# A change to a kernel

A Trainium2 kernel in raw Bass. Each change is traced through the code before it is run; then its result is given, and at the end why.

## The inputs

From the reference program:

~~~python
kernel_name = 'mk_decoder_preln_d1_seqx_r4_3ccc3a'
~~~

The reference program's inputs, by name, type and shape:

~~~text
x: float32 [16, 128, 1024]
ctx_4096: float32 [16, 128, 1024]
L0_attn_w_q_down: float32 [1024, 384]
L0_attn_w_q_up_nope: float32 [384, 4096]
L0_attn_w_q_up_rope: float32 [384, 2048]
L0_attn_w_kv_down: float32 [1024, 128]
L0_attn_w_k_rope: float32 [1024, 64]
L0_attn_w_uk: float32 [4096, 128]
L0_attn_w_uv: float32 [4096, 128]
L0_attn_w_out: float32 [4096, 1024]
L0_ffn_k0: bool [1024, 1024]
L0_ffn_s0: float32 []
L0_ffn_k1: bool [1024, 1024]
L0_ffn_s1: float32 []
L0_ffn_k2: bool [1024, 1024]
L0_ffn_s2: float32 []
~~~

## The kernel

This version passes the check below. Parts that the changes do not touch are left out, as marked.

~~~python
from contextlib import ExitStack
import numpy as np
import concourse.bass as bass
from concourse import mybir
F32 = mybir.dt.float32
F32R = mybir.dt.float32r
BF16 = mybir.dt.bfloat16
U8 = mybir.dt.uint8
I32 = mybir.dt.int32
ACT = mybir.ActivationFunctionType
ALU = mybir.AluOpType
AX_X = mybir.AxisListType.X
P = 128
BATCHES, SEQ, D = 16, 128, 1024
TOKENS = BATCHES * SEQ
KT = D // P
HEADS, QL, KVL, DN, DR, DV = 32, 384, 128, 128, 64, 128
QT = QL // P
HALF = DR // 2
QUAD = P // HALF
QUADS = HEADS // QUAD
PAIR = 2
PAIRS = HEADS // PAIR
CH = 512
CHUNKS = TOKENS // CH
BPC = CH // SEQ
GROUPS = 2
CPG = CHUNKS // GROUPS
BPG = BATCHES // GROUPS
# ... lines 30 to 32 left out
HEAD_W = QL + KVL + KVL + D
CQ_HI, CQ_LO = 0, QT * CH
KT_HI, KT_LO = 2 * QT * CH, 2 * QT * CH + CH
KV_HI, KV_LO = KT_LO + CH, KT_LO + 2 * CH
KR_HI, KR_LO = KT_LO + 3 * CH, KT_LO + 4 * CH
PACK = KR_LO + CH
def as_f32(ap):
    return ap.bitcast(F32)
# ... lines 41 to 44 left out
def project(nc, x, w_down, consts, tok_d):
    WC = 5 * P
    ctx = ExitStack()
    with ctx:
# ... lines 49 to 52 left out
        def sem(name):
            return ctx.enter_context(nc.semaphore(name))
# ... lines 55 to 57 left out
        ident = sb("pj_ident", [P, P])
# ... lines 59 to 76 left out
        w_in, const_in, x_in = sem("pj_w_in"), sem("pj_const_in"), sem("pj_x_in")
# ... lines 78 to 86 left out
        x_chunks = x.rearrange("(c b p) d -> c p b d", c=CHUNKS, p=P)
        block = ctx.enter_context(nc.Block())
        @block.sync
        def _(sp):
            sp.dma_start(ident[:], consts["ident"]).then_inc(const_in, 16)
            sp.dma_start(k_tab[:], consts["k_tab"]).then_inc(const_in, 16)
            sp.dma_start(xin[:], x_chunks[0]).then_inc(x_in, 16)
            sp.dma_start(w_raw[:], w_down).then_inc(w_in, 16)
            def store(c):
# ... lines 96 to 98 left out
                sp.dma_start(tok_d[c], as_f32(pack[:])).then_inc(stored, 16)
            with sp.Fori(0, CHUNKS - 1) as c:
                sp.wait_ge(hn_ready, BPC * (c + 1))
                sp.dma_start(xin[:], x_chunks[c + 1]).then_inc(x_in, 16)
                store(c)
            store(CHUNKS - 1)
            sp.wait_ge(stored, 16 * CHUNKS)
        @block.gpsimd
        def _(pool):
            pool.memset(as_f32(pack[DR:P, KR_LO:KR_LO + CH]), 0.0).then_inc(zeroed, 1)
        @block.scalar
        def _(act):
# ... lines 111 to 116 left out
            def chunk(c, last):
# ... lines 118 to 136 left out
                act.activation(pack[:, KV_HI:KV_HI + CH], kv_turned[:], ACT.Copy).then_inc(kv_hi, 1)
                act.wait_ge(rot_ready, c + 1)
                act.activation(pack[0:DR, KR_HI:KR_HI + CH], k_rot[:], ACT.Copy)
                act.activation(pack[DR:P, KR_HI:KR_HI + CH], k_rot[:], ACT.Copy).then_inc(kr_hi, 1)
# ... lines 141 to 144 left out
        def _(dve):
            def normalise(c):
# ... lines 147 to 163 left out
            dve.tensor_tensor(w_lo[:], w_raw[:], as_f32(w_hi[:]), ALU.subtract).then_inc(w_lo_done, 1)
            def chunk(c, last):
                for z in range(2 * BPC):
                    t, half = z // 2, z % 2
                    dve.wait_ge(turn_hi, 2 * BPC * c + z + 1)
                    at = (slice(None), slice(half * 4, half * 4 + 4), slice(t * P, (t + 1) * P))
                    dve.tensor_tensor(hT_lo[at], turned[z % 2][:].rearrange("p (k s) -> p k s", k=4),
                                      as_f32(hT_hi[at]), ALU.subtract).then_inc(turn_lo, 1)
# ... lines 172 to 184 left out
                dve.tensor_tensor(pack[:, KV_LO:KV_LO + CH], kv_turned[:],
                                  as_f32(pack[:, KV_HI:KV_HI + CH]), ALU.subtract).then_inc(kv_lo, 1)
# ... lines 187 to 192 left out
                dve.wait_ge(const_in, 32)
# ... lines 194 to 196 left out
                dve.tensor_tensor(k_rot[:], k_cos[:], k_sin[:], ALU.add).then_inc(rot_ready, 1)
                dve.wait_ge(rot_ready, c + 1)
                dve.wait_ge(kr_hi, c + 1)
                dve.tensor_tensor(pack[0:DR, KR_LO:KR_LO + CH], k_rot[:],
                                  as_f32(pack[0:DR, KR_HI:KR_HI + CH]), ALU.subtract).then_inc(kr_lo, 1)
# ... lines 202 to 205 left out
        def _(pe):
            pe.wait_ge(const_in, 32)
# ... lines 208 to 241 left out
def absorb(nc, w_heads, w_rope, wabs_d, wvo_d, wqr_d):
    ctx = ExitStack()
    with ctx:
        def sb(name, shape, dt=F32):
            return ctx.enter_context(nc.sbuf_tensor(name, shape, dt))
        def sem(name):
            return ctx.enter_context(nc.semaphore(name))
        UK, UV, OUT = QL, QL + KVL, QL + 2 * KVL
        raw = [sb(f"ab_raw{i}", [P, PAIR, HEAD_W]) for i in range(2)]
        hi = [sb(f"ab_hi{i}", [P, PAIR, HEAD_W], F32R) for i in range(2)]
        lo = [sb(f"ab_lo{i}", [P, PAIR, HEAD_W], F32R) for i in range(2)]
# ... lines 253 to 255 left out
        rope = sb("ab_rope", [P, 2, QT, 2, P], F32R)
# ... lines 257 to 259 left out
        rope_in, rope_hi, rope_lo, rope_out = (sem(f"ab_rope_{n}") for n in ("in", "hi", "lo", "out"))
# ... lines 261 to 267 left out
        def _(sp):
            with sp.Fori(0, QUADS) as q:
                sp.wait_ge(rope_lo, q)
# ... lines 271 to 275 left out
        def _(pool):
            with pool.Fori(0, QUADS) as q:
                pool.wait_ge(rope_lo, q + 1)
                pool.dma_start(wqr_d[q], as_f32(rope[:])).then_inc(rope_out, 16)
                for i in range(PPQ):
                    pool.wait_ge(abs_lo, PAIR * (PPQ * q + i + 1))
                    pool.dma_start(wabs_d[PPQ * q + i], as_f32(wabs[i][:])).then_inc(out_done[i], 16)
                    pool.wait_ge(vo_lo, 2 * PAIR * (PPQ * q + i + 1))
                    pool.dma_start(wvo_d[PPQ * q + i], as_f32(wvo[i][:])).then_inc(out_done[i], 16)
            pool.wait_ge(rope_out, 16 * QUADS)
            for i in range(PPQ):
                pool.wait_ge(out_done[i], 32 * QUADS)
        @block.scalar
        def _(act):
            with act.Fori(0, QUADS) as q:
                act.wait_ge(rope_in, 16 * (q + 1))
                act.wait_ge(rope_out, 16 * q)
                act.activation(rope[:, 0], rope_raw[:], ACT.Copy).then_inc(rope_hi, 1)
                for i in range(PPQ):
                    act.wait_ge(raw_in[i], 16 * (q + 1))
                    act.wait_ge(vo_ready, 2 * PAIR * PPQ * q)
                    act.activation(hi[i][:], raw[i][:], ACT.Copy).then_inc(split_hi, 1)
# ... lines 298 to 309 left out
        def _(dve):
            with dve.Fori(0, QUADS) as q:
                dve.wait_ge(rope_hi, q + 1)
                dve.tensor_tensor(rope[:, 1], rope_raw[:], as_f32(rope[:, 0]), ALU.subtract).then_inc(rope_lo, 1)
                for i in range(PPQ):
                    dve.wait_ge(split_hi, PPQ * q + i + 1)
                    dve.tensor_tensor(lo[i][:], raw[i][:], as_f32(hi[i][:]), ALU.subtract).then_inc(split_lo, 1)
                for i in range(PPQ):
                    for h in range(PAIR):
# ... lines 319 to 321 left out
                        dve.tensor_tensor(wabs[i][:, 1, :, cols], abs_bank[h][:],
                                          as_f32(wabs[i][:, 0, :, cols]), ALU.subtract).then_inc(abs_lo, 1)
                        for c in range(2):
                            cols = slice(c * CH, (c + 1) * CH)
                            dve.wait_ge(vo_hi, 2 * (PAIR * PPQ * q + n) + c + 1)
                            dve.tensor_tensor(wvo[i][:, 1, h, cols], vo_bank[2 * h + c][:],
                                              as_f32(wvo[i][:, 0, h, cols]), ALU.subtract).then_inc(vo_lo, 1)
        @block.tensor
        def _(pe):
            with pe.Fori(0, QUADS) as q:
                for i in range(PPQ):
                    pe.wait_ge(split_lo, PPQ * q + i + 1)
                    for h in range(PAIR):
# ... lines 335 to 341 left out
                        for k in range(QT):
                            ins = three_passes(pe, abs_bank[h][:, k, :],
                                               hi[i][:, h, k * P:(k + 1) * P], lo[i][:, h, k * P:(k + 1) * P],
                                               hi[i][:, h, UK:UV], lo[i][:, h, UK:UV], True, True)
                        ins.then_inc(abs_ready, 1)
                        for c in range(2):
                            cols = slice(OUT + c * CH, OUT + (c + 1) * CH)
                            ins = three_passes(pe, vo_bank[2 * h + c][:], hi[i][:, h, UV:OUT], lo[i][:, h, UV:OUT],
                                               hi[i][:, h, cols], lo[i][:, h, cols], True, True)
                            ins.then_inc(vo_ready, 1)
# ... lines 352 to 358 stand in the diff
            return ctx.enter_context(nc.sbuf_tensor(name, shape, dt))
        def bank(name):
            return ctx.enter_context(nc.psum_tensor(name, [P, CH], F32))
        def sem(name):
            return ctx.enter_context(nc.semaphore(name))
        tok = sb("at_tok", [P, CPG, PACK], F32R)
        acc = sb("at_acc", [P, BPG, D])
# ... lines 366 to 369 left out
        qrope = [sb(f"at_qrope{c}", [P, QUAD, CH], F32R) for c in range(CPG)]
# ... lines 371 to 380 left out
        ident = sb("at_ident", [P, P])
        ident_b = sb("at_ident_b", [P, P], BF16)
        mask = sb("at_mask", [P, SEQ])
        mask_b = sb("at_mask_b", [P, SEQ], BF16)
        cos = sb("at_cos", [P, SEQ])
        sin = sb("at_sin", [P, SEQ])
        qbank = [bank(f"at_qbank{i}") for i in range(2)]
# ... lines 388 to 394 stand in the diff
        qrope_in = [sem(f"at_qrope_in{c}") for c in range(CPG)]
        const_cast = sem("at_const_cast")
        ql_mm, ql_hi, ql_lo = sem("at_ql_mm"), sem("at_ql_hi"), sem("at_ql_lo")
        rope_mm, rope_cs, rope_sum = sem("at_rope_mm"), sem("at_rope_cs"), sem("at_rope_sum")
        rope_hi, rope_lo = sem("at_rope_hi"), sem("at_rope_lo")
        score_ready, max_ready, exp_ready = sem("at_score_ready"), sem("at_max_ready"), sem("at_exp_ready")
        rsum_ready, probs_ready = sem("at_rsum_ready"), sem("at_probs_ready")
        turn_ready, pT_hi_done, pT_lo_done = sem("at_turn_ready"), sem("at_pT_hi_done"), sem("at_pT_lo_done")
        value_ready, val_hi_done, val_lo_done = (sem(f"at_{n}") for n in ("value_ready", "val_hi_done", "val_lo_done"))
        out_ready = sem("at_out_ready")
        added = sem("at_added")
        def batch_cols(s, bl):
            b = 2 * (s % 2) + bl
# ... lines 408 to 507 stand in the diff
                          start=True, stop=False)
                for bl in range(2):
                    cols = batch_cols(s, bl)
                    def key(part):
                        return tok[:, c, part + cols.start:part + cols.stop]
                    for h in range(PAIR):
                        j = bl * PAIR + h
# ... lines 515 to 518 left out
                        pe.matmul(out, q_hi, key(KT_HI), start=False, stop=False)
                        pe.matmul(out, q_hi, key(KT_LO), start=False, stop=False)
                        pe.matmul(out, q_lo, key(KT_HI), start=False, stop=False)
                        pe.matmul(out, q_rope, key(KR_HI), start=False, stop=False)
                        ins = pe.matmul(out, q_rope, key(KR_LO), start=False, stop=last)
                ins.then_inc(score_ready, 1)
            def turn(m, s):
                pe.wait_ge(probs_ready, STEPS * m + s + 1)
# ... lines 527 to 534 stand in the diff
                    at = slice(bl * PAIR * SEQ, (bl + 1) * PAIR * SEQ)
                    ins = three_passes(pe, value[:, at], tok[:, c, KV_HI + cols.start:KV_HI + cols.stop],
                                       tok[:, c, KV_LO + cols.start:KV_LO + cols.stop],
                                       pT_hi[:, at], pT_lo[:, at], True, True)
                ins.then_inc(value_ready, 1)
            def output(m, s, bl):
                pair, _ = place(s)
                if bl == 0:
                    pe.wait_ge(val_lo_done, STEPS * m + s + 1)
                    pe.wait_ge(wvo_in[pair], 16 * (m + 1))
                for n in range(2):
                    pe.wait_ge(added, 4 * (STEPS * m + s) + 2 * bl + n + 1)
                    for h in range(PAIR):
                        at = slice((bl * PAIR + h) * SEQ, (bl * PAIR + h + 1) * SEQ)
                        cols = slice(n * CH, (n + 1) * CH)
                        ins = three_passes(pe, outb[n][:], val_hi[s % 2][:, at], val_lo[s % 2][:, at],
# ... lines 551 to 583 stand in the diff
            act.activation(ident_b[:], ident[:], ACT.Copy).then_inc(const_cast, 1)
            act.activation(mask_b[:], mask[:], ACT.Copy).then_inc(const_cast, 1)
# ... lines 586 to 597 stand in the diff
            def exps(m, s):
                i = s % 2
                act.wait_ge(max_ready, STEPS * m + s + 1)
                for j in range(PARTS):
                    ins = act.activation(probs[i][:, j, :], score[i][:, j * SEQ:(j + 1) * SEQ], ACT.Exp,
                                         bias=nmax[i][:, j:j + 1], accum_out=sums[i][:, j:j + 1])
                ins.then_inc(exp_ready, 1)
            def turn(m, s):
                act.wait_ge(turn_ready, STEPS * m + s + 1)
                act.activation(pT_hi[:], turned[:], ACT.Copy).then_inc(pT_hi_done, 1)
# ... lines 608 to 636 stand in the diff
                i = s % 2
# ... lines 638 to 665 stand in the diff
            dve.wait_ge(const_in, 64)
            def latent(m, u, h, n):
# ... lines 668 to 677 stand in the diff
                                             table[:].unsqueeze(1).to_broadcast([P, BPC, SEQ]), ALU.mult)
                times(0, 0, cos)
                times(1, 1, sin)
                times(2, 0, sin)
                times(3, 1, cos).then_inc(rope_cs, 1)
            def largest(m, s):
                i = s % 2
                dve.wait_ge(score_ready, STEPS * m + s + 1)
                dve.tensor_reduce(nmax[i][:], score[i][:].rearrange("p (j t) -> p j t", j=PARTS), AX_X, ALU.max,
                                  negate=True).then_inc(max_ready, 1)
            def recip(m, s):
                i = s % 2
                dve.wait_ge(exp_ready, STEPS * m + s + 1)
                dve.reciprocal(rsum[i][:], sums[i][:]).then_inc(rsum_ready, 1)
            def turn(m, s):
                dve.wait_ge(pT_hi_done, STEPS * m + s + 1)
                dve.tensor_tensor(pT_lo[:], turned[:], as_f32(pT_hi[:]), ALU.subtract).then_inc(pT_lo_done, 1)
            def values(m, s):
# ... lines 696 to 738 stand in the diff
    with ctx:
        def sb(name, shape, dt=F32):
            return ctx.enter_context(nc.sbuf_tensor(name, shape, dt))
        def many(n, name, shape, dt=F32):
            return [sb(f"{name}{i}", shape, dt) for i in range(n)]
        def banks(name, n=2):
            return [ctx.enter_context(nc.psum_tensor(f"{name}{i}", [P, CH], F32)) for i in range(n)]
        def sem(name):
            return ctx.enter_context(nc.semaphore(name))
# ... lines 748 to 766 left out
        ident = sb("cr_ident", [P, P])
        turned, score, out = banks("cr_turned"), banks("cr_score"), banks("cr_out")
        pT = banks("cr_pT", 1)[0]
        const_in, power_set = sem("cr_const_in"), sem("cr_power_set")
# ... lines 771 to 773 left out
        names = ("mv_done", "var_done", "rstd_done", "hn_ready", "turn_ready", "turn_hi", "turn_lo",
                 "ctx_hi_done", "ctx_lo_done", "score_ready", "max_ready", "exp_ready", "rtotal_ready", "pT_ready",
                 "pT_hi_done", "pT_lo_done", "out_ready")
        s = {n: sem(f"cr_{n}") for n in names}
        summed = sem("cr_summed")
        x1_b = x1_d.rearrange("(b p) d -> b p d", p=P)
        x2_b = x2_d.rearrange("(b p) d -> b p d", p=P)
        block = ctx.enter_context(nc.Block())
        def batches(eng, opening, turn):
            opening()
            with eng.Fori(0, BATCHES // SETS - 1) as n:
                for i in range(SETS):
                    turn(SETS * n + i, i, n, SETS)
            for i in range(SETS):
                turn(BATCHES - SETS + i, i, BATCHES // SETS - 1, SETS - 1 - i)
        @block.sync
        def _(sp):
            sp.sem_inc(x2_out[SETS - 1], 16)
            def load_x(b, i):
                sp.dma_start(xt[i][:], x1_b[b]).then_inc(x_in[i], 16)
            def load_context(b, i):
                sp.dma_start(ctx_raw[i][:], context[b]).then_inc(c_in[i], 16)
            def opening():
                load_x(0, 0)
                load_context(0, 0)
                sp.dma_start(ident[:], consts["ident"]).then_inc(const_in, 16)
                for b in range(1, SETS):
                    if b < SETS - 1:
                        load_x(b, b)
                    if b < 2:
                        load_context(b, b)
                for b in range(2, SETS):
                    sp.wait_ge(s["ctx_lo_done"], 2 * (b - 1))
                    load_context(b, b % 2)
            def turn(b, i, n, follow):
                if follow >= SETS - 1:
                    sp.wait_ge(x2_out[(i - 1) % SETS], 16 * (n + 1))
                    load_x(b + SETS - 1, (i - 1) % SETS)
                sp.wait_ge(summed, 2 * (b + 1) + 2)
                sp.dma_start(x2_b[b], xt[i][:]).then_inc(x2_out[i], 16)
                if follow >= SETS:
                    sp.wait_ge(s["ctx_lo_done"], 2 * (b + 3))
                    load_context(b + SETS, i % 2)
            batches(sp, opening, turn)
# ... lines 818 to 820 left out
        def _(pool):
            pool.memset(power[:], -0.5).then_inc(power_set, 1)
            pool.wait_ge(power_set, 1)
            def prepare(b, i):
                pool.wait_ge(s["var_done"], b + 1)
                pool.tensor_tensor(rstd[i % 2][:], var[i % 2][:], power[:], ALU.pow).then_inc(s["rstd_done"], 1)
                for part, (lo, hi) in enumerate(CUT):
                    pool.wait_ge(s["ctx_hi_done"], 2 * b + part + 1)
                    pool.tensor_tensor(ctx_lo[i][:, lo:hi], ctx_raw[i % 2][:, lo:hi], as_f32(ctx_hi[i][:, lo:hi]),
                                       ALU.subtract).then_inc(s["ctx_lo_done"], 1)
            def opening():
                prepare(0, 0)
                prepare(1, 1)
            def turn(b, i, n, follow):
                if follow >= 2:
                    prepare(b + 2, (i + 2) % SETS)
            batches(pool, opening, turn)
        @block.scalar
        def _(act):
# ... lines 840 to 849 left out
            def opening():
                cut(0, 0, 1)
                turn_hi(0, 0)
                cut(1, 1, 1)
            def turn(b, i, n, follow):
                act.wait_ge(s["max_ready"], b + 1)
                act.activation(probs[i % 2][:], score[i % 2][:, 0:SEQ], ACT.Exp, bias=nmax[i % 2][:, 0:1],
                               accum_out=total[i % 2][:, 0:1]).then_inc(s["exp_ready"], 1)
                if follow >= 1:
                    turn_hi(b + 1, (i + 1) % 2)
                act.wait_ge(s["pT_ready"], b + 1)
                act.activation(pT_hi[i % 2][:], pT[:, 0:SEQ], ACT.Copy).then_inc(s["pT_hi_done"], 1)
                if follow >= 2:
                    cut(b + 2, (i + 2) % SETS, 2 * n + i // 2 + 2)
            batches(act, opening, turn)
        @block.vector
        def _(dve):
            dve.sem_inc(summed, 2)
            def moments(b, i, n):
# ... lines 869 to 874 left out
                dve.tensor_scalar(var[i % 2][:], mv[i % 2][:, 1:2], EPS, None, ALU.add).then_inc(s["var_done"], 1)
            def normalise(b, i):
                dve.wait_ge(s["rstd_done"], b + 1)
                dve.tensor_scalar(hn[i % 2][:], xt[i][:], mv[i % 2][:, 0:1], rstd[i % 2][:, 0:1],
                                  ALU.subtract, ALU.mult).then_inc(s["hn_ready"], 1)
            def turn_lo(b, i):
                for half in range(2):
                    ks = slice(half * 4, half * 4 + 4)
                    dve.wait_ge(s["turn_hi"], 2 * b + half + 1)
                    dve.tensor_tensor(qT_lo[i][:, ks, :], turned[half][:].rearrange("p (k s) -> p k s", k=4),
                                      as_f32(qT_hi[i][:, ks, :]), ALU.subtract).then_inc(s["turn_lo"], 1)
            def largest(b, i):
                dve.wait_ge(s["score_ready"], b + 1)
                dve.tensor_reduce(nmax[i][:], score[i][:, 0:SEQ], AX_X, ALU.max, negate=True).then_inc(s["max_ready"], 1)
            def opening():
                moments(0, 0, 1)
                normalise(0, 0)
                moments(1, 1, 1)
                turn_lo(0, 0)
                normalise(1, 1)
                largest(0, 0)
            def turn(b, i, n, follow):
# ... lines 897 to 910 left out
                for c in range(2):
                    cols = slice(c * CH, (c + 1) * CH)
                    dve.wait_ge(s["out_ready"], 2 * b + c + 1)
                    dve.scalar_tensor_tensor(out=xt[i][:, cols], in0=out[c][:], scalar=rtotal[i % 2][:, 0:1],
                                             in1=xt[i][:, cols], op0=ALU.mult, op1=ALU.add).then_inc(summed, 1)
            batches(dve, opening, turn)
        @block.tensor
        def _(pe):
            pe.wait_ge(const_in, 16)
# ... lines 920 to 928 left out
            def scores(b, i):
                pe.wait_ge(s["turn_lo"], 2 * (b + 1))
                pe.wait_ge(s["ctx_lo_done"], 2 * b + 1)
                for k in range(KT):
                    cols = slice(D + k * P, D + (k + 1) * P)
                    ins = three_passes(pe, score[i % 2][:, 0:SEQ], qT_hi[i % 2][:, k, :], qT_lo[i % 2][:, k, :],
                                       ctx_hi[i][:, cols], ctx_lo[i][:, cols], k == 0, k == KT - 1)
                ins.then_inc(s["score_ready"], 1)
            def opening():
                turn_hn(0, 0, None)
                scores(0, 0)
            def turn(b, i, n, follow):
                if follow >= 1:
                    turn_hn(b + 1, (i + 1) % 2, 2 * b + 1)
                pe.wait_ge(s["exp_ready"], b + 1)
                pe.transpose(pT[:, 0:SEQ], probs[i % 2][:], ident[:]).then_inc(s["pT_ready"], 1)
                if follow >= 1:
                    scores(b + 1, (i + 1) % SETS)
                pe.wait_ge(s["pT_lo_done"], b + 1)
                pe.wait_ge(s["ctx_lo_done"], 2 * (b + 1))
                for c in range(2):
                    cols = slice(c * CH, (c + 1) * CH)
                    pe.wait_ge(summed, 2 * b + c + 1)
                    three_passes(pe, out[c][:], pT_hi[i % 2][:], pT_lo[i % 2][:], ctx_hi[i][:, cols],
                                 ctx_lo[i][:, cols], True, True).then_inc(s["out_ready"], 1)
            batches(pe, opening, turn)
def feed(nc, x2_d, signs, scales, consts, out_d):
# ... lines 956 to 958 left out
    with ctx:
# ... lines 960 to 963 left out
        def sem(name):
            return ctx.enter_context(nc.semaphore(name))
# ... lines 966 to 976 left out
        ident = sb("ff_ident", [P, P])
# ... lines 978 to 984 left out
        const_in, power_set = sem("ff_const_in"), sem("ff_power_set")
# ... lines 986 to 1002 left out
        def _(sp):
            sp.dma_start(xt[0][:], x2_c[0]).then_inc(x_in[0], 16)
            for to, name in ((ident, "ident"), (sign_mul, "sign_mul"), (sign_add, "sign_add")):
                sp.dma_start(to[:], consts[name]).then_inc(const_in, 16)
            sp.dma_start(scale[:], scales).then_inc(const_in, 16)
# ... lines 1008 to 1024 left out
            for i in range(2):
                sp.wait_ge(y_out[i], 16 * (CHUNKS // 2))
        @block.gpsimd
        def _(pool):
# ... lines 1029 to 1034 left out
            pool.wait_ge(const_in, 64)
# ... lines 1036 to 1042 left out
        def _(act):
            def turn(c, i, t):
                for half in range(2):
                    act.wait_ge(s["turn_ready"], 2 * BPC * c + 2 * t + half + 1)
                    act.activation(act_hi[i][:, half * 4:half * 4 + 4, t * P:(t + 1) * P],
                                   turned[half][:].rearrange("p (k s) -> p k s", k=4), ACT.Copy).then_inc(s["turn_hi"], 1)
            def hidden(c, i, layer):
                to = act_hi[1 - i] if layer == 0 else act_hi[i]
                for m in range(KT):
# ... lines 1052 to 1058 left out
                    act.activation(to[:, m, :], hid[:, m % 2, :], ACT.Copy).then_inc(s["hid_hi"], 1)
# ... lines 1060 to 1065 left out
            act.wait_ge(const_in, 64)
# ... lines 1067 to 1076 left out
        def _(dve):
            def moments(c, i, n):
# ... lines 1079 to 1087 left out
                dve.tensor_scalar(var[:], mv[:, :, 1], EPS, None, ALU.add).then_inc(s["var_done"], 1)
            def normalise(c, i, t):
                if t == 0:
                    dve.wait_ge(s["rstd_done"], c + 1)
                dve.tensor_scalar(hn[:, t % 2, :], xt[i][:, t, :], mv[:, t, 0:1], rstd[:, t:t + 1],
                                  ALU.subtract, ALU.mult).then_inc(s["hn_ready"], 1)
            def turn(c, i, t):
                for half in range(2):
                    at = (slice(None), slice(half * 4, half * 4 + 4), slice(t * P, (t + 1) * P))
                    dve.wait_ge(s["turn_hi"], 2 * BPC * c + 2 * t + half + 1)
                    dve.tensor_tensor(act_lo[i][at], turned[half][:].rearrange("p (k s) -> p k s", k=4),
                                      as_f32(act_hi[i][at]), ALU.subtract).then_inc(s["turn_lo"], 1)
            def hidden(c, i, layer):
                at = 1 - i if layer == 0 else i
# ... lines 1102 to 1137 left out
        def _(pe):
            def turn(c, i, t):
                pe.wait_ge(s["hn_ready"], BPC * c + t + 1)
                for half in range(2):
                    if t:
                        pe.wait_ge(s["turn_lo"], 2 * BPC * c + 2 * (t - 1) + half + 1)
                    for j in range(4):
                        k = half * 4 + j
                        ins = pe.transpose(turned[half][:, j * P:(j + 1) * P], hn[:, t % 2, k * P:(k + 1) * P], ident[:])
                    ins.then_inc(s["turn_ready"], 1)
            def hidden(c, i, layer):
                at = i if layer == 0 else 1 - i
# ... lines 1150 to 1187 left out
def build(nc, a, out):
    def scratch(name, shape):
        return nc.dram_tensor(name, shape, F32, kind="Internal").ap()
    tok_d = scratch("tok_d", [CHUNKS, P, PACK])
# ... lines 1192 to 1194 left out
    x1_d = scratch("x1_d", [TOKENS, D])
# ... lines 1196 to 1201 left out
def constants():
# ... lines 1203 to 1208 left out
    cos, sin = np.cos(angle).astype(np.float32), np.sin(angle).astype(np.float32)
# ... lines 1210 to 1212 left out
    return {
        "ident": np.eye(P, dtype=np.float32),
        "mask": np.where(np.tril(np.ones((SEQ, SEQ), bool)), 0, MASKED).astype(np.float32),
        "cos": np.tile(cos, (QUAD, 1)),
        "sin": np.tile(sin, (QUAD, 1)),
# ... lines 1218 to 1253 left out
~~~

## The check

Each version is built for the chip and then run in the instruction-level simulator with its race detector on. The run must end, and the outputs must be finite and agree with the reference within bounds. A version can fail by a data race, a semaphore race, a deadlock, NaN or inf, wrong values, a read of memory that it has not written, or a refusal by the build. The simulator fills memory that was never written with NaN and refuses most reads of bytes that still belong to an earlier tile.

## Change 1, to the kernel above

~~~diff
--- before.py
+++ after.py
@@ -352,7 +352,8 @@
 def attend(nc, x, tok_d, wabs_d, wvo_d, wqr_d, consts, x1_d):
     STEPS, UNITS, ROPES = 8, 4, CPG
     PARTS = 2 * PAIR
-    USE = [0, 1, 2, 3, 4, 7, 8, 11]
+    ROPE_CHUNK = {2: 0, 4: 1}
+    USE = [0, 1, 2, 5, 6, 9, 10, 11]
     ctx = ExitStack()
     with ctx:
         def sb(name, shape, dt=F32):
@@ -388,7 +389,9 @@
         score = [bank(f"at_score{i}") for i in range(2)]
         turned, value = bank("at_turned"), bank("at_value")
         outb = [bank(f"at_out{i}") for i in range(2)]
-        const_in, tok_in, acc_in, x1_out = (sem(f"at_{n}") for n in ("const_in", "tok_in", "acc_in", "x1_out"))
+        const_in = sem("at_const_in")
+        cq_in, key_in, kv_in, acc_in, x1_out = ([sem(f"at_{n}{c}") for c in range(CPG)]
+                                                for n in ("cq_in", "key_in", "kv_in", "acc_in", "x1_out"))
         wabs_in = [sem(f"at_wabs_in{i}") for i in range(2)]
         wvo_in = [sem(f"at_wvo_in{i}") for i in range(2)]
         wqr_in = sem("at_wqr_in")
@@ -408,100 +411,149 @@
             return slice(b * SEQ, (b + 1) * SEQ)
         def place(s):
             return (s // 2) // CPG % 2, (s // 2) % CPG
-        def slots(one_slot, m, ahead):
-            for s in range(STEPS):
-                one_slot(m, s, STEPS * (1 + ahead))
-        x_groups = x.rearrange("(g b p) d -> g p b d", g=GROUPS, p=P)
-        x1_groups = x1_d.rearrange("(g b p) d -> g p b d", g=GROUPS, p=P)
-        tok_groups = tok_d.rearrange("(g c) p n -> g p c n", g=GROUPS)
+        x_chunks = x.rearrange("(c b p) d -> c p b d", c=CHUNKS, p=P)
+        x1_chunks = x1_d.rearrange("(c b p) d -> c p b d", c=CHUNKS, p=P)
         block = ctx.enter_context(nc.Block())
-        def groups(eng, opening, quad, closing=None):
-            with eng.Fori(0, GROUPS) as g:
-                opening(g)
+        def quads(eng, opening, slot):
+            opening()
+            for g in range(GROUPS):
                 with eng.Fori(0, QUADS - 1) as q:
-                    quad(g * QUADS + q, q, 1)
-                quad(g * QUADS + (QUADS - 1), QUADS - 1, 0)
-                if closing:
-                    closing(g)
+                    for s in range(STEPS):
+                        slot(g * QUADS + q, s, 2 * STEPS, lambda k: g)
+                for s in range(STEPS):
+                    slot(g * QUADS + QUADS - 1, s, 2 * STEPS if g < GROUPS - 1 else STEPS, lambda k: g + k // STEPS)
         @block.sync
         def _(sp):
-            for to, name in ((ident, "ident"), (mask, "mask"), (cos, "cos"), (sin, "sin")):
-                sp.dma_start(to[:], consts[name]).then_inc(const_in, 16)
             def load_wabs(i, q):
                 sp.dma_start(as_f32(wabs[i][:]), wabs_d[2 * q + i]).then_inc(wabs_in[i], 16)
             def load_wvo(i, q):
                 sp.dma_start(as_f32(wvo[i][:]), wvo_d[2 * q + i]).then_inc(wvo_in[i], 16)
             def load_wqr(q):
                 sp.dma_start(as_f32(wqr[:]), wqr_d[q]).then_inc(wqr_in, 16)
+            def load_tokens(g, c, lo, hi, done):
+                sp.dma_start(as_f32(tok[:, c, lo:hi]), tok_d[CPG * g + c][:, lo:hi]).then_inc(done[c], 16)
+            def load_queries(g, c):
+                load_tokens(g, c, CQ_HI, KT_HI, cq_in)
+            def load_keys(g, c):
+                load_tokens(g, c, KT_HI, KV_HI, key_in)
+                load_tokens(g, c, KR_HI, PACK, key_in)
+            def load_values(g, c):
+                load_tokens(g, c, KV_HI, KR_HI, kv_in)
+            def load_x(g, c):
+                sp.dma_start(acc[:, BPC * c:BPC * (c + 1), :], x_chunks[CPG * g + c]).then_inc(acc_in[c], 16)
+            def store_x1(g, c):
+                sp.dma_start(x1_chunks[CPG * g + c], acc[:, BPC * c:BPC * (c + 1), :]).then_inc(x1_out[c], 16)
             def relayout(m, c):
                 sp.wait_ge(rope_lo, 2 * (ROPES * m + c + 1))
                 for h in range(QUAD):
                     for j in range(4):
                         sp.dma_start(as_f32(qrope[c][j * HALF:(j + 1) * HALF, h, :]),
                                      as_f32(rope_parts[h * HALF:(h + 1) * HALF, j, :])).then_inc(qrope_in[c], 16)
-            def opening(g):
-                sp.wait_ge(out_ready, 4 * STEPS * QUADS * g)
-                load_wqr(0)
-                sp.dma_start(as_f32(tok[:]), tok_groups[g]).then_inc(tok_in, 16)
-                load_wabs(0, 0)
-                sp.wait_ge(x1_out, 16 * g)
-                sp.dma_start(acc[:], x_groups[g]).then_inc(acc_in, 16)
-                load_wvo(0, 0)
-                load_wabs(1, 0)
-                load_wvo(1, 0)
-                for c in range(ROPES):
-                    relayout(g * QUADS, c)
-            def quad(m, q, ahead):
-                if not ahead:
-                    return
+            def quad(m, q1, q2, switch):
                 sp.wait_ge(ql_mm, PAIR * (UNITS * m + 2))
-                load_wabs(0, q + 1)
-                sp.wait_ge(rope_mm, ROPES * (m + 1))
-                load_wqr(q + 1)
+                load_wabs(0, q1)
+                if switch:
+                    sp.wait_ge(ql_mm, PAIR * (UNITS * m + 3))
+                    load_queries(switch, 0)
+                    sp.wait_ge(score_ready, STEPS * m + 6)
+                    load_keys(switch, 0)
                 sp.wait_ge(ql_mm, PAIR * (UNITS * m + 4))
-                load_wabs(1, q + 1)
+                load_wabs(1, q1)
+                if switch:
+                    load_queries(switch, 1)
                 sp.wait_ge(out_ready, 4 * (STEPS * m + 4))
-                load_wvo(0, q + 1)
-                for c in range(ROPES):
-                    relayout(m + 1, c)
+                load_wvo(0, q1)
+                relayout(m + 1, 0)
+                if switch:
+                    sp.wait_ge(value_ready, STEPS * m + 6)
+                    load_values(switch, 0)
+                sp.wait_ge(score_ready, STEPS * m + 8)
+                if q2 is not None:
+                    load_wqr(q2)
+                if switch:
+                    load_keys(switch, 1)
+                relayout(m + 1, 1)
+                if switch:
+                    sp.wait_ge(added, 4 * (STEPS * m + 6) + 2)
+                    store_x1(switch - 1, 0)
+                    sp.wait_ge(value_ready, STEPS * m + 8)
+                    load_values(switch, 1)
+                    sp.wait_ge(x1_out[0], 16 * switch)
+                    load_x(switch, 0)
                 sp.wait_ge(out_ready, 4 * STEPS * (m + 1))
-                load_wvo(1, q + 1)
-            def closing(g):
-                sp.wait_ge(added, 4 * STEPS * QUADS * (g + 1) + 2)
-                sp.dma_start(x1_groups[g], acc[:]).then_inc(x1_out, 16)
-            groups(sp, opening, quad, closing)
-            sp.wait_ge(x1_out, 16 * GROUPS)
+                load_wvo(1, q1)
+                if switch:
+                    sp.wait_ge(added, 4 * (STEPS * m + 8) + 2)
+                    store_x1(switch - 1, 1)
+                    sp.wait_ge(x1_out[1], 16 * switch)
+                    load_x(switch, 1)
+            load_wqr(0)
+            load_queries(0, 0)
+            for to, name in ((ident, "ident"), (mask, "mask"), (cos, "cos"), (sin, "sin")):
+                sp.dma_start(to[:], consts[name]).then_inc(const_in, 16)
+            load_wabs(0, 0)
+            load_queries(0, 1)
+            load_keys(0, 0)
+            relayout(0, 0)
+            load_values(0, 0)
+            sp.wait_ge(rope_mm, ROPES)
+            load_wqr(1)
+            relayout(0, 1)
+            load_wvo(0, 0)
+            load_x(0, 0)
+            load_wabs(1, 0)
+            load_keys(0, 1)
+            load_values(0, 1)
+            load_x(0, 1)
+            load_wvo(1, 0)
+            for g in range(GROUPS):
+                more = g < GROUPS - 1
+                with sp.Fori(0, QUADS - 2) as q:
+                    quad(g * QUADS + q, q + 1, q + 2, None)
+                quad(g * QUADS + QUADS - 2, QUADS - 1, 0 if more else None, None)
+                if more:
+                    quad(g * QUADS + QUADS - 1, 0, 1, g + 1)
+            for c in range(CPG):
+                sp.wait_ge(added, 4 * (STEPS * (GROUPS * QUADS - 1) + 6 + 2 * c) + 2)
+                store_x1(GROUPS - 1, c)
+            for c in range(CPG):
+                sp.wait_ge(x1_out[c], 16 * GROUPS)
         @block.tensor
         def _(pe):
             pe.wait_ge(const_cast, 2)
-            def latent(m, u, h, n, ropes, after_rope):
+            def latent(m, u, h, g, n, ropes, latents):
                 pair, c = place(2 * u)
-                before = PAIR * (m * UNITS + u) + h
                 if h == 0:
+                    pe.wait_ge(cq_in[c], 16 * (g + 1))
                     pe.wait_ge(wabs_in[pair], 16 * (m + u // UNITS + 1))
                 pe.wait_ge(rope_cs, ropes)
-                pe.wait_ge(ql_lo, before if after_rope else before - 1)
+                if latents is not None:
+                    pe.wait_ge(ql_lo, latents)
                 cols = slice(h * P, (h + 1) * P)
                 for k in range(QT):
                     ins = three_passes(pe, qbank[n % 2][:], wabs[pair][:, 0, k, cols], wabs[pair][:, 1, k, cols],
                                        tok[:, c, CQ_HI + k * CH:CQ_HI + (k + 1) * CH],
                                        tok[:, c, CQ_LO + k * CH:CQ_LO + (k + 1) * CH], k == 0, k == QT - 1)
                 ins.then_inc(ql_mm, 1)
-            def rope(m, c, n, latents):
+            def rope(m, c, g, n, ropes, latents):
+                pe.wait_ge(cq_in[c], 16 * (g + 1))
                 pe.wait_ge(wqr_in, 16 * (m + 1))
-                pe.wait_ge(rope_cs, ROPES * m + c)
-                pe.wait_ge(ql_lo, latents)
+                if ropes is not None:
+                    pe.wait_ge(rope_cs, ropes)
+                if latents is not None:
+                    pe.wait_ge(ql_lo, latents)
                 for half in range(2):
                     for k in range(QT):
                         ins = three_passes(pe, qbank[(n + half) % 2][:], wqr[:, 0, k, half], wqr[:, 1, k, half],
                                            tok[:, c, CQ_HI + k * CH:CQ_HI + (k + 1) * CH],
                                            tok[:, c, CQ_LO + k * CH:CQ_LO + (k + 1) * CH], k == 0, k == QT - 1)
                 ins.then_inc(rope_mm, 1)
-            def scores(m, s):
+            def scores(m, s, g):
                 pair, c = place(s)
                 u = s // 2
                 pe.wait_ge(ql_lo, PAIR * (UNITS * m + u + 1))
                 if pair == 0 and s % 2 == 0:
+                    pe.wait_ge(key_in[c], 2 * 16 * (g + 1))
                     pe.wait_ge(qrope_in[c], 16 * 16 * (m + s // STEPS + 1))
                 sc = score[s % 2]
                 pe.matmul(sc[:], ident_b[:], mask_b[:].unsqueeze(1).to_broadcast([P, PARTS, SEQ]),
@@ -527,8 +579,9 @@
                 for j in range(PARTS):
                     ins = pe.transpose(turned[:, j * SEQ:(j + 1) * SEQ], probs[s % 2][:, j, :], ident[:])
                 ins.then_inc(turn_ready, 1)
-            def values(m, s):
+            def values(m, s, g):
                 _, c = place(s)
+                pe.wait_ge(kv_in[c], 16 * (g + 1))
                 pe.wait_ge(pT_lo_done, STEPS * m + s + 1)
                 for bl in range(2):
                     cols = batch_cols(s, bl)
@@ -551,33 +604,36 @@
                                            wvo[pair][:, 0, h, cols], wvo[pair][:, 1, h, cols],
                                            h == 0, h == PAIR - 1)
                     ins.then_inc(out_ready, 1)
-            def opening(g):
-                m = g * QUADS
-                pe.wait_ge(tok_in, 16 * (g + 1))
-                rope(m, 0, 0, PAIR * UNITS * m)
+            def opening():
+                rope(0, 0, 0, 0, None, None)
                 for u in range(2):
                     for h in range(PAIR):
-                        latent(m, u, h, PAIR * u + h, ROPES * m + 1, u + h == 0)
-                rope(m, 1, 0, PAIR * (UNITS * m + 2))
-                scores(m, 0)
-                scores(m, 1)
-                turn(m, 0)
-                values(m, 0)
-            def slot(m, s, end):
+                        n = PAIR * u + h
+                        latent(0, u, h, 0, n, 1, n - 1 if n > 1 else None)
+                rope(0, 1, 0, 0, 1, 2 * PAIR)
+                scores(0, 0, 0)
+                scores(0, 1, 0)
+                turn(0, 0)
+                values(0, 0, 0)
+            def slot(m, s, end, of):
                 if s + 1 < end:
                     turn(m, s + 1)
                 if s + 2 < end:
-                    scores(m, s + 2)
+                    scores(m, s + 2, of(s + 2))
                 output(m, s, 0)
+                u = s // 2 + 2
+                latents = PAIR * (UNITS * m + u) + s % 2
+                more = end > STEPS
+                if u < end // 2:
+                    ropes = ROPES * (m + 1) + (sum(t < s for t in ROPE_CHUNK) if more else 0)
+                    latent(m, u, s % 2, of(2 * u), USE[s], ropes, latents)
                 if s + 1 < end:
-                    values(m, s + 1)
+                    values(m, s + 1, of(s + 1))
                 output(m, s, 1)
-                if s // 2 + 2 < end // 2:
-                    ropes = ROPES * (m + 1) + (s > 4) + (s > 6)
-                    latent(m, s // 2 + 2, s % 2, USE[s], ropes, s in (0, 5, 7))
-                    if s in (4, 6):
-                        rope(m + 1, (s - 4) // 2, USE[s] + 1, PAIR * (UNITS * m + 2) + s + 1)
-            groups(pe, opening, lambda m, q, ahead: slots(slot, m, ahead))
+                if s in ROPE_CHUNK and more:
+                    c = ROPE_CHUNK[s]
+                    rope(m + 1, c, of(STEPS), USE[s] + 1, ROPES * (m + 1) + c, latents + 1)
+            quads(pe, opening, slot)
         @block.scalar
         def _(act):
             act.wait_ge(const_in, 64)
@@ -586,12 +642,10 @@
             def latent(m, u, h, n):
                 act.wait_ge(ql_mm, PAIR * (UNITS * m + u) + h + 1)
                 act.activation(qlat[u % 2][:, 0, h, :], qbank[n % 2][:], ACT.Copy).then_inc(ql_hi, 1)
-            def rope(m, c):
+            def rope(m, c, moved):
                 at = ROPES * m + c
-                if c == 0:
-                    act.wait_ge(qrope_in[1], 256 * m)
-                else:
-                    act.wait_ge(qrope_in[0], 256 * (m + 1))
+                if moved is not None:
+                    act.wait_ge(qrope_in[1 - c], moved)
                 for half in range(2):
                     act.wait_ge(rope_sum, 2 * at + half + 1)
                     act.activation(rope_parts[:, half, :], rope_tmp[:, 2 * half, :], ACT.Copy).then_inc(rope_hi, 1)
@@ -608,29 +662,29 @@
             def values(m, s):
                 act.wait_ge(value_ready, STEPS * m + s + 1)
                 act.activation(val_hi[s % 2][:], value[:], ACT.Copy).then_inc(val_hi_done, 1)
-            def opening(g):
-                m = g * QUADS
-                rope(m, 0)
+            def opening():
+                rope(0, 0, None)
                 for u in range(2):
                     for h in range(PAIR):
-                        latent(m, u, h, PAIR * u + h)
-                rope(m, 1)
-                exps(m, 0)
-                exps(m, 1)
-                turn(m, 0)
-                values(m, 0)
-            def slot(m, s, end):
+                        latent(0, u, h, PAIR * u + h)
+                rope(0, 1, 256)
+                exps(0, 0)
+                exps(0, 1)
+                turn(0, 0)
+                values(0, 0)
+            def slot(m, s, end, of):
                 if s + 1 < end:
                     turn(m, s + 1)
                 if s + 2 < end:
                     exps(m, s + 2)
+                if s // 2 + 2 < end // 2:
+                    latent(m, s // 2 + 2, s % 2, USE[s])
                 if s + 1 < end:
                     values(m, s + 1)
-                if s // 2 + 2 < end // 2:
-                    latent(m, s // 2 + 2, s % 2, USE[s])
-                    if s in (4, 6):
-                        rope(m + 1, (s - 4) // 2)
-            groups(act, opening, lambda m, q, ahead: slots(slot, m, ahead))
+                if s - 1 in ROPE_CHUNK and end > STEPS:
+                    c = ROPE_CHUNK[s - 1]
+                    rope(m + 1, c, 256 * (m + 1 + c))
+            quads(act, opening, slot)
         @block.gpsimd
         def _(pool):
             def normalise(m, s):
@@ -638,28 +692,33 @@
                 pool.wait_ge(rsum_ready, STEPS * m + s + 1)
                 pool.tensor_tensor(probs[i][:], probs[i][:], rsum[i][:].unsqueeze(2).to_broadcast([P, PARTS, SEQ]),
                                    ALU.mult).then_inc(probs_ready, 1)
-            def rope(m, c):
+            def rope_sums(m, c):
                 at = ROPES * m + c
                 pool.wait_ge(rope_cs, at + 1)
                 for half, op in ((0, ALU.subtract), (1, ALU.add)):
                     pool.tensor_tensor(rope_tmp[:, 2 * half, :], rope_tmp[:, 2 * half, :],
                                        rope_tmp[:, 2 * half + 1, :], op).then_inc(rope_sum, 1)
+            def rope_low(m, c):
+                at = ROPES * m + c
                 for half in range(2):
                     pool.wait_ge(rope_hi, 2 * at + half + 1)
                     pool.tensor_tensor(rope_parts[:, 2 + half, :], rope_tmp[:, 2 * half, :],
                                        as_f32(rope_parts[:, half, :]), ALU.subtract).then_inc(rope_lo, 1)
-            def opening(g):
-                m = g * QUADS
-                rope(m, 0)
-                rope(m, 1)
-                normalise(m, 0)
-                normalise(m, 1)
-            def slot(m, s, end):
+            def opening():
+                for c in range(ROPES):
+                    rope_sums(0, c)
+                    rope_low(0, c)
+                normalise(0, 0)
+                normalise(0, 1)
+            def slot(m, s, end, of):
+                finish = s - 1 in ROPE_CHUNK and end > STEPS
+                if finish:
+                    rope_sums(m + 1, ROPE_CHUNK[s - 1])
                 if s + 2 < end:
                     normalise(m, s + 2)
-                if s in (4, 6) and s + 2 < end and end > STEPS:
-                    rope(m + 1, (s - 4) // 2)
-            groups(pool, opening, lambda m, q, ahead: slots(slot, m, ahead))
+                if finish:
+                    rope_low(m + 1, ROPE_CHUNK[s - 1])
+            quads(pool, opening, slot)
         @block.vector
         def _(dve):
             dve.sem_inc(added, 2)
@@ -668,10 +727,10 @@
                 dve.wait_ge(ql_hi, PAIR * (UNITS * m + u) + h + 1)
                 dve.tensor_tensor(qlat[u % 2][:, 1, h, :], qbank[n % 2][:], as_f32(qlat[u % 2][:, 0, h, :]),
                                   ALU.subtract).then_inc(ql_lo, 1)
-            def rope(m, c, n):
-                at = ROPES * m + c
-                dve.wait_ge(rope_mm, at + 1)
-                dve.wait_ge(rope_lo, 2 * at)
+            def rope(m, c, n, used):
+                dve.wait_ge(rope_mm, ROPES * m + c + 1)
+                if used is not None:
+                    dve.wait_ge(rope_lo, used)
                 def times(out, half, table):
                     return dve.tensor_tensor(rope_tmp[:, out, :].rearrange("p (b s) -> p b s", b=BPC),
                                              qbank[(n + half) % 2][:].rearrange("p (b s) -> p b s", b=BPC),
@@ -696,43 +755,44 @@
                 dve.wait_ge(val_hi_done, STEPS * m + s + 1)
                 dve.tensor_tensor(val_lo[s % 2][:], value[:], as_f32(val_hi[s % 2][:]),
                                   ALU.subtract).then_inc(val_lo_done, 1)
-            def add(m, s, bl, n):
+            def add(m, s, bl, n, g):
                 _, c = place(s)
+                if bl == 0 and n == 0:
+                    dve.wait_ge(acc_in[c], 16 * (g + 1))
                 at = acc[:, BPC * c + 2 * (s % 2) + bl, n * CH:(n + 1) * CH]
                 dve.wait_ge(out_ready, 4 * (STEPS * m + s) + 2 * bl + n + 1)
                 dve.tensor_tensor(at, outb[n][:], at, ALU.add).then_inc(added, 1)
-            def opening(g):
-                m = g * QUADS
-                rope(m, 0, 0)
+            def opening():
+                rope(0, 0, 0, None)
                 for u in range(2):
                     for h in range(PAIR):
-                        latent(m, u, h, PAIR * u + h)
-                rope(m, 1, 0)
-                largest(m, 0)
-                largest(m, 1)
-                recip(m, 0)
-                recip(m, 1)
-                turn(m, 0)
-                dve.wait_ge(acc_in, 16 * (g + 1))
-                values(m, 0)
-            def slot(m, s, end):
+                        latent(0, u, h, PAIR * u + h)
+                rope(0, 1, 0, 2)
+                largest(0, 0)
+                largest(0, 1)
+                recip(0, 0)
+                recip(0, 1)
+                turn(0, 0)
+                values(0, 0)
+            def slot(m, s, end, of):
                 if s + 1 < end:
                     turn(m, s + 1)
                 if s + 2 < end:
                     largest(m, s + 2)
-                add(m, s, 0, 0)
+                add(m, s, 0, 0, of(s))
                 if s + 2 < end:
                     recip(m, s + 2)
-                add(m, s, 0, 1)
+                add(m, s, 0, 1, of(s))
+                if s // 2 + 2 < end // 2:
+                    latent(m, s // 2 + 2, s % 2, USE[s])
                 if s + 1 < end:
                     values(m, s + 1)
-                add(m, s, 1, 0)
-                add(m, s, 1, 1)
-                if s // 2 + 2 < end // 2:
-                    latent(m, s // 2 + 2, s % 2, USE[s])
-                    if s in (4, 6):
-                        rope(m + 1, (s - 4) // 2, USE[s] + 1)
-            groups(dve, opening, lambda m, q, ahead: slots(slot, m, ahead))
+                add(m, s, 1, 0, of(s))
+                add(m, s, 1, 1, of(s))
+                if s in ROPE_CHUNK and end > STEPS:
+                    c = ROPE_CHUNK[s]
+                    rope(m + 1, c, USE[s] + 1, 2 * (ROPES * (m + 1) + c))
+            quads(dve, opening, slot)
 def cross(nc, x1_d, context, consts, x2_d):
     SETS = 4
     ctx = ExitStack()
~~~

### Trace

1. The hunks, in order.
 - `USE` becomes [0,1,2,5,6,9,10,11] and `ROPE_CHUNK` {2:0, 4:1} appears (qbank parity).
 - `tok_in`, `acc_in`, `x1_out` become per-chunk lists, with `cq_in`, `key_in`, `kv_in`.
 - `quads` replaces `groups`: one opening, Python groups.
 - SP: split token loads, `quad` with a switch part, new preamble and tail.
 - PE: latent, rope, scores and values gain waits; latent moves before values; rope goes to slots 2 and 4.
 - ACT and Pool: rope runs at slots 3 and 5; Pool's rope is split around normalise.
 - DVE: `add` waits on `acc_in[c]`; latent moves before values; rope goes to slots 2 and 4.

2. qbank (PSUM). Opening: rope n=0 takes banks 0,1. Latents n=0..3 wait `rope_cs` 1, and n=2,3 wait `ql_lo` 1,2, which frees the bank used two earlier. `rope(0, 1, 0, 0, 1, 2 * PAIR)` waits `ql_lo` 4. In slot s, `latents` = 2(4m+u)+s%2 with u=s//2+2, exactly the number of latents already issued. Slot 2: latent in bank 0, waits 8m+6; rope n=3 takes banks 1,0 and waits `ql_lo` 8m+7, covering that latent. Slot 3 (n=5, bank 1) waits `rope_cs` 2(m+1)+1, the slot-2 rope. Slot 4: latent n=6, rope n=7 on banks 1,0, `ql_lo` 8m+9. Slot 5 (n=9) waits 2(m+1)+2. Slots 6,7 use banks 0,1. Both rope banks are released by the last `times`, which increments `rope_cs`. DVE and ACT use the same USE values. Closed.

3. qlat. Could ACT overwrite `qlat[u % 2]` while scores of unit u-2 read it? Slot s makes unit s//2+2; scores up to step s+2 precede that latent on PE. The Trainium skill's TensorE page says MATMULs start and complete in program order, so `ql_mm` covers those reads. DVE follows `ql_hi`.

4. rope_tmp and rope_parts. DVE rope c=0 waits `rope_lo` 4(m+1), all earlier lows; c=1 waits 4(m+1)+2, the low of c=0. `rope_low` itself waits `rope_hi`, so ACT's reads are over. ACT overwrites `rope_parts` after `qrope_in[1 - c]`: for c=0, `qrope_in[1]`≥256(m+1), the relayout of (m,1); for c=1, `qrope_in[0]`≥256(m+2), the relayout of (m+1,0). Opening has 256, the relayout (0,0). Each is a full count of sixteen DMAs, with no later batch issued before the wait is met.

5. qrope. Relayout (m+1,0) follows `out_ready` 4(8m+4), the end of slot 3. Scores step 5, the last reader of chunk 0, was issued at slot 3 before output(3). Relayout (m+1,1) follows `score_ready` 8m+8, covering steps 6,7. Step 8 waits `qrope_in[0]` at 256(m+2). Ordered.

6. wqr and the weights. rope(m+1,1) is issued in slot 4; scores step 7 in slot 5, so `score_ready` 8m+8 frees wqr. Counts: preamble 2 loads, m=0..5 load 2..7, m=6 loads 0 and m=7 loads 1. PE rope(8,0) needs `wqr_in` 144 = 9 loads: preamble 2, six, and m=6's. Preamble load 1 waits `rope_mm` 2. wabs[0] is reloaded at `ql_mm` 2(4m+2), wabs[1] at 2(4m+4), matching units 0,1 and 2,3. wvo[0] follows output step 3, wvo[1] step 7.

7. The token switch at m=7, g=0. Queries chunk 0: `ql_mm` 62 covers units 0..2; the next reader, rope(8,0) at slot 2, waits `cq_in[0]` 32 since `of(STEPS)`=1. Queries chunk 1: `ql_mm` 64 covers unit 3; rope(8,1) at slot 4 waits `cq_in[1]` 32. Keys chunk 0: `score_ready` 62 covers steps 0,1,4,5; step 8 waits `key_in[0]` 64, two DMAs per group. Keys chunk 1 after 64; step 10, in the next quad, waits `key_in[1]` 64. Values: `value_ready` 62 and 64; values(8) at slot 7 waits `kv_in[0]` 32. Do the ranges cover every column? CQ_HI..KT_HI, KT_HI..KV_HI, KV_HI..KR_HI and KR_HI..PACK partition it.

8. acc. Chunk 0 is added at steps 0,1,4,5. `added` starts at 2, so 4(8·7+6)+2 means step 5 is added. The reload waits `x1_out[0]` 16 after the store. DVE add of step 0 in m=8 waits `acc_in[0]` 32. Chunk 1 uses 4(64)+2, then `x1_out[1]`; step 2 of m=8 waits `acc_in[1]` 32. The tail uses steps 6 and 8 of m=15, which has no SP quad and reads weights already loaded by quad(14).

9. Could the new slot order hang? Slot 3: Pool sums need DVE slot 2; normalise(5) needs recip(5); rope_low needs ACT at the end of slot 3, whose values(4) needs PE latent and values. None needs a later Pool instruction, as probs of step 4 came in slot 2. Slot 5: ACT needs relayout (m+1,0), hence PE output step 3 and Pool's slot-3 lows; both precede. At the switch, SP stands at `score_ready` 62; PE reaches step 5 in slot 3 with only queries chunk 0, loaded already. Rope(8,1) comes at slot 4, after that wait clears. SP then needs `value_ready` 62 (slot 4), `score_ready` 64 (slot 5), `rope_lo` (Pool slot 5) and `value_ready` 64 (slot 6). What PE needs in slots 6 and 7 is keys 0, qrope 0 and values 0, all issued earlier. No cycle.

10. Preamble. PE rope(0,0) needs wqr and queries 0, first on SP. The relayout (0,0) wait needs only those plus constants. `rope_mm` 2 needs four latents with wabs[0] and queries 0,1, all issued before. ACT rope(0,1) needs relayout (0,0), issued. Keys 0 and values 0 precede. Sound.

11. Moved latent between output(s,0) and values(s+1). PE latent needs `ql_lo` of the previous slot and `rope_cs`; DVE reaches add(s,0,1) from output(s,0), then latent via ACT, whose latent sits after exps(s+2). All three agree on order. The `turned` rewrite for s+1 follows values(s), which waited `pT_lo_done`; the `value` rewrite follows output(s,0), which waited `val_lo_done`. Both survive.

12. Last quad: `end`=8, so units stop at 3, no rope, and `ropes`=32 equals the total made. `of` stays at g for k<8. Operands keep old forms; loads slice a free axis inside the tensor, and no SBUF is added.

13. No fault found. The riskiest new access is the reload of queries chunk 0 while m=7 is still running, closed by `sp.wait_ge(ql_mm, PAIR * (UNITS * m + 3))` and PE's `cq_in[c]` wait. The forecast is a pass, with some doubt left for the omitted lines.

Verdict before the run: it passes the check (chance of passing: 88 in 100).

### Result

The version passed the check.

## Why change 1 passed

A near version deadlocked:

~~~text
DeadlockException: Deadlock detected!
simulate(): machine quiescent with 25 timeline(s) still parked — deadlock:
  core 0 I-1399: parked on SemWait { wait: SyncWait { sync_type: semaphore, id: 182, ant_name: Some("at_added"), wait_mode: sem_ge_imm, wait_value: Some(506), wait_reg: None }, receive_overhead_ns: 0 }
  core 0 I-4128: parked on SemWait { wait: SyncWait { sync_type: semaphore, id: 166, ant_name: Some("at_rope_cs"), wait_mode: sem_ge_imm, wait_value: Some(33), wait_reg: None }, receive_overhead_ns: 12 }
[cut]
~~~

From that version to this one:

~~~diff
--- before.py
+++ after.py
@@ -624,10 +624,12 @@
                 u = s // 2 + 2
                 latents = PAIR * (UNITS * m + u) + s % 2
+                more = end > STEPS
                 if u < end // 2:
-                    latent(m, u, s % 2, of(2 * u), USE[s], ROPES * (m + 1) + (s > 2) + (s > 4), latents)
+                    ropes = ROPES * (m + 1) + (sum(t < s for t in ROPE_CHUNK) if more else 0)
+                    latent(m, u, s % 2, of(2 * u), USE[s], ropes, latents)
                 if s + 1 < end:
                     values(m, s + 1, of(s + 1))
                 output(m, s, 1)
-                if s in ROPE_CHUNK and end > STEPS:
+                if s in ROPE_CHUNK and more:
                     c = ROPE_CHUNK[s]
                     rope(m + 1, c, of(STEPS), USE[s] + 1, ROPES * (m + 1) + c, latents + 1)
~~~

The weakest place is the last quad, m=15, where no next quad exists to rope for. `rope_cs` rises by 1 per rope chunk: 2 in the opening and 2 in each of m=0..14, so 32 in all. Latents still run there in slots 0 to 3, since `u < end // 2` with `end`=8 admits u=2 and 3.

The near version passed `ROPES * (m + 1) + (s > 2) + (s > 4)`. In slot 3 of m=15 that is 32+1=33, a value nothing can produce. Its message names exactly this: `at_rope_cs` parked at `wait_value: Some(33)`. The other printed wait, `at_added` 506 = 4·(8·15+6)+2, is the SP tail store of chunk 0. It needs step 5 added, and PE stands in slot 3, so it is a likely consequence.

Here `(sum(t < s for t in ROPE_CHUNK) if more else 0)` leaves the wait at 32 when `end` is 8. When `end` is 16 it gives 0 up to slot 2, 1 in slots 3 and 4, and 2 from slot 5. Those are the ropes issued in slots 2 and 4, so the qbank reuse keeps its wait. m=7 has `end`=16 and does make its ropes.

The deciding rule comes from the code: a wait may not exceed the increments that will be made. The message confirms it.

On a chip. No chip run of this version is shown, and a pass in the simulator leaves that open.

The trace in hindsight. The forecast was right. Step 12 decided it: "no rope, and `ropes`=32 equals the total made". The recount agrees, 2+15·2=32, and it is the very count the near version missed by asking for 33. Step 2 closes the other side: slots 3 and 5 wait for the ropes of slots 2 and 4, so dropping the extra terms in the last quad exposes no bank. Step 9's list for slots 6 and 7 leaves out `cq_in[1]`, but that wait was already met by the rope in slot 4. Step 13 rated the queries reload riskiest; the near run points to the `rope_cs` count instead. The pass settles, for the simulator, the doubt left for omitted lines.

To carry over. When a loop is re-cut so that its last trip skips some producers, recount each wait that the last trip still executes against the total increments ever made, as with `rope_cs` at m=15.
